# A change to a kernel

A Trainium2 kernel in raw Bass. Each change is traced through the code before it is run; then its result is given, and at the end why.

## The inputs

From the reference program:

~~~python
kernel_name = 'mk_adj_resnorm_d2_adj_r2_696db3'
~~~

The reference program's inputs, by name, type and shape:

~~~text
x: float32 [128, 128, 256]
adj: float32 [128, 128]
L0_gnn_weight: float32 [256, 256]
L0_gnn_bias: float32 [256]
L1_gnn_w3_w: float32 [256, 512]
L1_gnn_w3_b: float32 [256]
L1_gnn_u3_w: float32 [256, 256]
L1_gnn_u3_b: float32 [256]
L1_gnn_w4_w: float32 [256, 512]
L1_gnn_w4_b: float32 [256]
L1_gnn_w5_w: float32 [256, 512]
L1_gnn_w5_b: float32 [256]
L1_gnn_u5_w: float32 [256, 256]
L1_gnn_u5_b: float32 [256]
~~~

## The kernel

This version passes the check below. Parts that the changes do not touch are left out, as marked.

~~~python
from contextlib import ExitStack
import concourse.bass as bass
from concourse import mybir
F32 = mybir.dt.float32
F32R = mybir.dt.float32r
ALU = mybir.AluOpType
ACT = mybir.ActivationFunctionType
P = 128
G = 4
C = 2
Q = 32
BLOCKS = P // Q
STEPS = 3
EPS = 1e-5
def gnn_kernel(nc, x, adj_t, w0, b0, w3_t, w4_t, w5_t, u3_t, u5_t, biases, out):
    B, N, D = x.shape
    assert N == P and D == C * P and B % G == 0
    GROUPS = B // G
    COLS = G * N
    WIDE = C * COLS
    RUN = G * Q
    MOVED = 16 * BLOCKS
    X_RING = 4
    H_RING = 8
    NAT_RING = 8
    FOUR = 4
    ROUND = FOUR * STEPS
    SLOTS = GROUPS * STEPS
    def at(s):
        return FOUR * (s // ROUND) + s % FOUR, s % ROUND // FOUR
    def slot_of(g, t):
        return ROUND * (g // FOUR) + FOUR * t + g % FOUR
    def output_slot(g):
        return slot_of(g, STEPS - 1) + 1 + (0 if g >= GROUPS - FOUR else 2 * (g % FOUR))
    def group_at(s, offset):
        g, rest = divmod(s - offset, STEPS)
        return g if rest == 0 and FOUR <= g < GROUPS else None
    def output_at(s, offset):
        return [g for g in range(GROUPS) if output_slot(g) + offset == s]
    GRAPH, WEIGHTS, NORM = -12, -10, -9
    SUM_UP, RESULT, STORE = 1, 2, 3
    END = output_slot(GROUPS - 1) + STORE
    MOVES = []
# ... lines 44 to 48 left out
    x_groups = x.rearrange("(n b) m d -> n m b d", b=G)
    out_groups = out.rearrange("(n b) m d -> n m b d", b=G)
    with ExitStack() as ctx:
        def sb(name, shape, dt=F32):
            return ctx.enter_context(nc.sbuf_tensor(name, shape, dt))
        def sem(name):
            return ctx.enter_context(nc.semaphore(name))
        def some(n, make, name, *args):
            return [make(f"{name}_{'abcdefgh'[i]}", *args) for i in range(n)]
        def scratch(name):
            return nc.dram_tensor(name, [P, BLOCKS, C * RUN], F32, kind="Internal").ap()
# ... lines 60 to 65 left out
        minus_half, minus_one, eps = sb("minus_half", [P, G]), sb("minus_one", [P, G]), sb("eps", [P, G])
        w0_raw = sb("w0_raw", [P, C, D])
        w0_hi, w0_lo = sb("w0_hi", [P, C, D], F32R), sb("w0_lo", [P, C, D], F32R)
        NAMES = ("w4", "w5", "u3", "w3", "u5")
        gate_hi = {n: sb(f"{n}_hi", [P, C, D], F32R) for n in NAMES}
        gate_lo = {n: sb(f"{n}_lo", [P, C, D], F32R) for n in NAMES}
        x_in = some(X_RING, sb, "x_in", [P, G, D])
        ax_hi, ax_lo = sb("ax_hi", [P, C, COLS], F32R), sb("ax_lo", [P, C, COLS], F32R)
# ... lines 74 to 86 left out
        def as_weights(buffer):
            return buffer[:, :, :].rearrange("p b (k o) -> p (b k) o", o=D)
        w_raw = {"w3": as_weights(result[0]), "w4": as_weights(result[1]), "w5": as_weights(h_blocks[0])}
        u_raw = {"u3": as_weights(h_blocks[1])[:, 0:C, :], "u5": as_weights(h_blocks[1])[:, C:2 * C, :]}
        gate_raw = {**{n: w[:, 0:C, :] for n, w in w_raw.items()}, **u_raw}
# ... lines 92 to 95 left out
        h0_norm, out_norm = norm_buffers("h0"), norm_buffers("out")
        h0_scratch = scratch("h0_scratch")
        h_scratch, a_scratch = some(2, scratch, "h_scratch"), some(2, scratch, "a_scratch")
        def bank_pair(name):
            return ctx.enter_context(nc.psum_tensor(name, [P, C, COLS], F32))
        ps_r, ps_h, ps_a, ps_l = bank_pair("ps_r"), bank_pair("ps_h"), bank_pair("ps_a"), bank_pair("ps_l")
        def by_node(ps):
            return ps[:, :, :].rearrange("p c (b d) -> p (c b) d", d=D)
        def in_batches(h0):
            return h0[:, :, :, :].rearrange("p i c x -> p (i c x)").rearrange("p (b d) -> p b d", d=D)
        def first_banks(g):
            return (ps_a, ps_l, ps_h, ps_l)[g] if g < FOUR else ps_l
        def first_parts(g):
            return (nat_hi, nat_lo) if g in (1, 3) else (ax_hi, ax_lo)
        def chunks_first(tensor):
            return tensor[:, :, :, :].rearrange("p j c x -> p c j x")
        def in_quadrants(tensor):
            return tensor[:, :, :].rearrange("p c (j x) -> p c j x", j=BLOCKS)
        def rows_of(tensor, b):
            return tensor[:, :, :, b * Q:(b + 1) * Q].rearrange("p i c f -> p c i f")
        adj_in, w0_in, bias_in_s, gate_bias_in = sem("adj_in"), sem("w0_in"), sem("bias_in_s"), sem("gate_bias_in")
        gate_in = {n: sem(n + "_in") for n in NAMES}
        x_loaded, out_stored = some(X_RING, sem, "x_loaded"), some(2, sem, "out_stored")
        h0_written, h0_moved = sem("h0_written"), sem("h0_moved")
        h_written, h_moved = some(2, sem, "h_written"), some(2, sem, "h_moved")
        a_written, a_moved = some(2, sem, "a_written"), some(2, sem, "a_moved")
        adj_hi_ready, adj_ready = sem("adj_hi_ready"), sem("adj_ready")
        w0_hi_ready, w0_ready = sem("w0_hi_ready"), sem("w0_ready")
        gate_sum, gates_hi_ready, gates_ready = sem("gate_sum"), sem("gates_hi_ready"), sem("gates_ready")
        idle_ready = sem("idle_ready")
        biases_ready, norm_constants = sem("biases_ready"), sem("norm_constants")
        ax_done, y_done, a_done = sem("ax_done"), sem("y_done"), sem("a_done")
        u_done, r_done, z_done, h_done = sem("u_done"), sem("r_done"), sem("z_done"), sem("h_done")
        ax_hi_ready, nat_hi_ready, h_hi_ready = sem("ax_hi_ready"), sem("nat_hi_ready"), sem("h_hi_ready")
# ... lines 130 to 132 left out
        ax_lo_ready, nat_lo_ready, h_lo_ready = sem("ax_lo_ready"), sem("nat_lo_ready"), sem("h_lo_ready")
# ... lines 134 to 137 left out
        y_added, h0_stats, h0_var, rows_ready = sem("y_added"), sem("h0_stats"), sem("h0_var"), sem("rows_ready")
        res_added, out_stats, out_var = sem("res_added"), sem("out_stats"), sem("out_var")
        x_biased = sem("x_biased")
        h0_var_eps, h0_rstd, h0_mean, h0_shift = sem("h0_var_eps"), sem("h0_rstd"), sem("h0_mean"), sem("h0_shift")
# ... lines 142 to 145 left out
        def _(sp):
            def weights(w):
                return w.rearrange("(c p) o -> p c o", p=P)
            def load_gate(name, w):
                sp.dma_start(w_raw[name] if name in w_raw else u_raw[name], weights(w)).then_inc(gate_in[name], 16)
            def load(g):
                if g >= X_RING:
                    sp.wait_ge(h0_ready, g - X_RING + 1)
                sp.dma_start(x_in[g % X_RING][:, :, :], x_groups[g]).then_inc(x_loaded[g % X_RING], 16)
            def to_dram(dst, blocks, written):
                sp.dma_start(dst, blocks).then_inc(written, 16)
# ... lines 157 to 188 left out
            def write_h0(g):
                sp.wait_ge(h0_blocks_ready, g + 1)
                if g >= 1:
                    sp.wait_ge(h0_moved, g * MOVED)
                to_dram(h0_scratch, h0_blocks[:, :, :], h0_written)
# ... lines 194 to 198 left out
            def store(g):
                sp.wait_ge(out_ready, g + 1)
                sp.dma_start(out_groups[g], result[g % 2][:, :, :]).then_inc(out_stored[g % 2], 16)
            sp.dma_start(adjt[:, :], adj_t).then_inc(adj_in, 16)
            load(0)
            sp.dma_start(w0_raw[:, :, :], weights(w0)).then_inc(w0_in, 16)
            sp.dma_start(bias_row[:, :], b0.to_broadcast([P, D])).then_inc(bias_in_s, 16)
            load(1)
            load(2)
            load_gate("w4", w4_t)
            load(3)
            load_gate("w5", w5_t)
            load_gate("u3", u3_t)
            load_gate("w3", w3_t)
            load_gate("u5", u5_t)
            sp.dma_start(bias_in[:, :, :], biases).then_inc(gate_bias_in, 16)
# ... lines 215 to 238 left out
        def _(pe):
            def split_product(psum, name, hi, lo, start, stop, signal=None, wait=None, outputs=range(C)):
                w_hi, w_lo = gate_hi[name], gate_lo[name]
                for o in outputs:
                    for n, (w, v) in enumerate(((w_hi, hi), (w_lo, hi), (w_hi, lo))):
                        for c in range(C):
                            if wait is not None and o == 0:
                                wait(n, c)
                            mm = pe.matmul(psum[:, o, :], w[:, c, o * P:(o + 1) * P], v[:, c, :],
                                           start=start and n == 0 and c == 0, stop=stop and n == 2 and c == C - 1,
                                           skip_group_check=True)
                    if signal is not None:
                        mm.then_inc(signal, 1)
            def first_graph(g):
                banks = first_banks(g)
                pe.wait_ge(x_loaded[g % X_RING], (g // X_RING + 1) * 16)
                if g == FOUR - 1:
                    pe.wait_ge(y_added, 2)
                if g >= FOUR:
                    pe.wait_ge(y_added, g)
                for c in range(C):
                    for b in range(G):
                        mm = pe.matmul(banks[:, c, b * N:(b + 1) * N], x_in[g % X_RING][:, b, c * P:(c + 1) * P],
                                       adjt[:, :], start=True, stop=True)
                mm.then_inc(ax_done, 1)
            def first_weights(g):
                banks, (hi, lo) = first_banks(g), first_parts(g)
                pe.wait_ge(ax_lo_ready, g + 1)
                for b in range(G):
                    for c in range(C):
                        cols = slice(b * N, (b + 1) * N)
                        for n, (v, w) in enumerate(((hi, w0_hi), (hi, w0_lo), (lo, w0_hi))):
                            mm = pe.matmul(by_node(banks)[:, b, :], v[:, c, cols], w[:, c, :],
                                           start=n == 0 and c == 0, stop=n == 2 and c == C - 1,
                                           skip_group_check=True)
                mm.then_inc(y_done, 1)
            def graph_by_features(g):
                pe.wait_ge(h0_ready, g + 1)
                if g == 0:
                    pe.wait_ge(y_added, 1)
                else:
                    pe.wait_ge(a_lo_ready, g)
                rows = in_batches(h0_nat[FOUR + g])
                for c in range(C):
                    for b in range(G):
                        mm = pe.matmul(ps_a[:, c, :].rearrange("p (j b e) -> p j b e", b=G, e=Q)[:, :, b, :],
                                       rows[:, b, c * P:(c + 1) * P], adjt[:, :].rearrange("p (j e) -> p j e", e=Q),
                                       start=True, stop=True)
                mm.then_inc(a_done, 1)
            def graph(s):
                n = s - FOUR
                if n < 0:
                    graph_by_features(s)
                    return
                pe.wait_ge(nat_hi_ready, n + 1)
                if n >= 1:
                    pe.wait_ge(a_blocks_ready, n)
                else:
                    pe.wait_ge(a_lo_ready, FOUR)
                for c in range(C):
                    for k, (w, v) in enumerate(((adj_hi, nat_hi), (adj_lo, nat_hi), (adj_hi, nat_lo))):
                        if c == 0 and k == 2:
                            pe.wait_ge(nat_lo_ready, n + 1)
                        mm = pe.matmul(ps_a[:, c, :], w[:, :], v[:, c, :], start=k == 0, stop=k == 2,
                                       skip_group_check=True)
                mm.then_inc(a_done, 1)
            def state_product(s):
                def h_parts(k, c):
                    if (k, c) == (0, 0):
                        pe.wait_ge(h_hi_ready, s + 1)
                    if (k, c) == (2, 0):
                        pe.wait_ge(h_lo_ready, s + 1)
                if s == 0:
                    split_product(ps_r, "u3", h_hi, h_lo, False, True, r_done, h_parts)
                    return
                pe.wait_ge(z_ready, 2 * s)
                split_product(ps_r, "u3", h_hi, h_lo, True, False, None, h_parts, range(0, C - 1))
                split_product(ps_r, "u3", h_hi, h_lo, True, False, u_done, None, range(C - 1, C))
            def a_products(s):
                half = s % 2
                def a_parts(k, c):
                    if (k, c) == (0, 0):
                        pe.wait_ge(a_hi_ready, s + 1)
                    if (k, c) == (2, 0):
                        pe.wait_ge(a_lo_ready, s + 1)
                if s == 0:
                    pe.wait_ge(gates_ready, 1)
                    split_product(ps_r, "w4", a_hi[half], a_lo[half], True, False, None, a_parts)
                    pe.wait_ge(gates_ready, 2)
                    pe.wait_ge(y_added, 3)
                else:
                    split_product(ps_r, "w4", a_hi[half], a_lo[half], False, True, r_done, a_parts)
                    pe.wait_ge(hv_ready, 2 * s)
                split_product(ps_h, "w5", a_hi[half], a_lo[half], True, False)
            def gates(s):
                half = s % 2
                if s == 0:
                    pe.wait_ge(gates_ready, 4)
                for o in range(C):
                    pe.wait_ge(r_ready, 2 * s + o + 1)
                    split_product(ps_r, "w3", a_hi[half], a_lo[half], False, True, z_done, None, range(o, o + 1))
                def rh_parts(k, c):
                    if k == 0:
                        pe.wait_ge(rh_hi_ready, 2 * s + c + 1)
                    if k == 2:
                        pe.wait_ge(rh_lo_ready, 2 * s + c + 1)
                if s == 0:
                    pe.wait_ge(gates_ready, 5)
                split_product(ps_h, "u5", rh_hi, rh_lo, False, True, h_done, rh_parts)
            def first_layer(s):
                if (g := group_at(s, GRAPH)) is not None:
                    first_graph(g)
                if (g := group_at(s, WEIGHTS)) is not None:
                    first_weights(g)
            pe.wait_ge(idle_ready, 1)
            for _ in range(10):
                pe.matmul(ps_r[:, 0, 0:P], idle_in[:, :], idle_in[:, :], start=True, stop=True)
            pe.wait_ge(adj_in, 16)
            first_graph(0)
            first_graph(1)
            pe.wait_ge(w0_ready, 1)
            first_weights(0)
            first_graph(2)
            first_weights(1)
            first_weights(2)
            first_graph(3)
            graph(0)
            first_weights(3)
            a_products(0)
            graph(1)
            pe.wait_ge(gates_ready, 3)
            state_product(0)
            first_layer(0)
            gates(0)
            for s in range(1, SLOTS):
                if s + 1 < SLOTS:
                    if s + 1 == FOUR:
                        pe.wait_ge(adj_ready, 1)
                    graph(s + 1)
                state_product(s)
                first_layer(s)
                a_products(s)
                gates(s)
        @block.scalar
        def _(act):
            def copy(dst, src):
                return act.activation(dst, src, ACT.Copy)
            def first_graph_high(g):
                hi, _ = first_parts(g)
                act.wait_ge(ax_done, g + 1)
                if g >= FOUR:
                    act.wait_ge(y_done, g)
                elif g >= 2:
                    act.wait_ge(y_done, g - 1)
                copy(hi[:, :, :], first_banks(g)[:, :, :]).then_inc(ax_hi_ready, 1)
            def first_norm(g):
                act.wait_ge(h0_shift, g + 1)
                if FOUR <= g < 2 * FOUR:
                    act.wait_ge(a_done, g - FOUR + 1)
                    act.wait_ge(h0_blocks_ready, g - FOUR + 1)
                _, _, _, rstd, _, shift = h0_norm
                for b in range(G):
                    if g < FOUR:
                        nm = act.activation(in_batches(h0_nat[FOUR + g])[:, b, :], x_in[g % X_RING][:, b, :],
                                            ACT.Identity, bias=shift[:, b:b + 1], scale=rstd[:, b:b + 1])
                    else:
                        nm = act.activation(rows_of(h0_nat[g % NAT_RING], b),
                                            x_in[g % X_RING][:, b, :].rearrange("p (c i f) -> p c i f", c=C, f=Q),
                                            ACT.Identity, bias=shift[:, b:b + 1], scale=rstd[:, b:b + 1])
                nm.then_inc(h0_ready, 1)
            def first_rows(g):
                act.wait_ge(h0_ready, g + 1)
                for b in range(G):
                    cp = copy(rows_of(h0_nat[g], b), in_batches(h0_nat[FOUR + g])[:, b, :].rearrange(
                        "p (c i f) -> p c i f", c=C, f=Q))
                cp.then_inc(rows_ready, 1)
# ... lines 415 to 424 left out
            def node_high(s):
                n, (g, t) = s - FOUR, at(s)
                if n >= 1:
                    act.wait_ge(a_done, s)
                else:
                    act.wait_ge(y_done, FOUR)
                if t == 0:
                    act.wait_ge(h0_ready, g + 1)
                    src = h0_nat[g % NAT_RING]
                else:
                    m = nth_move[g, t - 1]
                    act.wait_ge(h_moved[m % 2], (m // 2 + 1) * MOVED)
                    src = h_landed[m % 2]
                copy(in_quadrants(nat_hi), chunks_first(src)).then_inc(nat_hi_ready, 1)
            def state_high(s):
                g, t = at(s)
                if s == 1:
                    act.wait_ge(r_done, 2)
                elif s > 1:
                    act.wait_ge(u_done, s - 1)
                if t == 0:
                    act.wait_ge(h0_moved, (g + 1) * MOVED)
                else:
                    act.wait_ge(h_ready, slot_of(g, t - 1) + 1)
                copy(in_quadrants(h_hi), chunks_first(h_t[g % H_RING])).then_inc(h_hi_ready, 1)
            def graph_high(s):
                n, half = s - FOUR, s % 2
                if s >= 2:
                    act.wait_ge(z_done, 2 * (s - 1))
                if n < 0:
                    act.wait_ge(a_done, s + 1)
                    copy(a_hi[half][:, :, :], ps_a[:, :, :]).then_inc(a_hi_ready, 1)
                else:
                    act.wait_ge(a_moved[n % 2], (n // 2 + 1) * MOVED)
                    copy(in_quadrants(a_hi[half]), chunks_first(a_landed)).then_inc(a_hi_ready, 1)
            def gate_high(name):
                copy(gate_hi[name][:, :, :], gate_raw[name]).then_inc(gates_hi_ready, 1)
            def reset_gate(s):
                for c in range(C):
                    act.wait_ge(r_done, 2 * s + c + 1)
                    act.activation(rh[:, c, :], ps_r[:, c, :], ACT.Sigmoid, bias=bias_r[:, c:c + 1]).then_inc(r_ready, 1)
            def reset_high(s):
                for c in range(C):
                    act.wait_ge(rh_ready, 2 * s + c + 1)
                    copy(rh_hi[:, c, :], rh[:, c, :]).then_inc(rh_hi_ready, 1)
# ... lines 470 to 475 left out
            def candidate(s, c):
                act.wait_ge(h_done, 2 * s + c + 1)
                act.activation(hv[:, c, :], ps_h[:, c, :], ACT.Tanh, bias=bias_h[:, c:c + 1]).then_inc(hv_ready, 1)
            act.wait_ge(w0_in, 16)
            copy(w0_hi[:, :, :], w0_raw[:, :, :]).then_inc(w0_hi_ready, 1)
            first_graph_high(0)
            act.wait_ge(adj_in, 16)
            copy(adj_hi[:, :], adjt[:, :]).then_inc(adj_hi_ready, 1)
            first_graph_high(1)
            first_graph_high(2)
            act.wait_ge(gate_sum, 1)
            gate_high("w4")
            first_norm(0)
            first_graph_high(3)
            graph_high(0)
            act.wait_ge(gate_sum, 2)
            gate_high("w5")
            first_norm(1)
            act.wait_ge(gate_in["u3"], 16)
            gate_high("u3")
            state_high(0)
            graph_high(1)
            act.wait_ge(gate_sum, 4)
            gate_high("w3")
            act.wait_ge(gate_in["u5"], 16)
            gate_high("u5")
            act.wait_ge(biases_ready, 1)
            for s in range(END + 1):
# ... lines 504 to 506 left out
                    node_high(s + 2)
                if 2 <= s + 1 < SLOTS:
                    state_high(s + 1)
                if (g := group_at(s, GRAPH)) is not None:
                    first_graph_high(g)
                if s < SLOTS:
                    reset_gate(s)
                    reset_high(s)
                if s == 0:
                    state_high(1)
                    first_norm(2)
                if 2 <= s + 1 < SLOTS:
                    graph_high(s + 1)
                if s == 1:
                    first_norm(3)
                if s < FOUR:
                    first_rows(s)
                if (g := group_at(s, NORM)) is not None:
                    first_norm(g)
                for g in output_at(s, RESULT):
# ... lines 527 to 531 left out
        def _(dve):
            def low_part(dst, full, hi):
                return dve.tensor_tensor(dst, full, hi.bitcast(F32), ALU.subtract)
            def statistics(norm, rows, measured, aggregated, g, consumed):
                sums, meanvar = norm[0], norm[1]
                for b in range(G):
                    st = dve.bn_stats(sums[:, b, :], rows(b))
                st.then_inc(measured, 1)
                if g >= 1:
                    dve.wait_ge(consumed, g)
                dve.wait_ge(measured, g + 1)
                for b in range(G):
                    mv = dve.bn_aggr(meanvar[:, b, :], sums[:, b, :])
                mv.then_inc(aggregated, 1)
            def first_graph_low(g):
                hi, lo = first_parts(g)
                dve.wait_ge(ax_hi_ready, g + 1)
                low_part(lo[:, :, :], first_banks(g)[:, :, :], hi[:, :, :]).then_inc(ax_lo_ready, 1)
            def first_sum(g):
                rows = x_in[g % X_RING]
                dve.wait_ge(y_done, g + 1)
                dve.wait_ge(x_biased, g + 1)
                dve.tensor_tensor(rows[:, :, :], by_node(first_banks(g)), rows[:, :, :], ALU.add).then_inc(y_added, 1)
                dve.wait_ge(y_added, g + 1)
                statistics(h0_norm, lambda b: rows[:, b, :], h0_stats, h0_var, g, h0_shift)
            def first_blocks(g):
                dve.wait_ge(h0_ready, g + 1)
                if g >= 1:
                    dve.wait_ge(h0_written, g * 16)
                if g < FOUR:
                    rows = in_batches(h0_nat[FOUR + g])
                    by_batch = h0_blocks[:, :, :].rearrange("p i (c b f) -> p b c i f", c=C, f=Q)
                    for b in range(G):
                        tr = dve.transpose(by_batch[:, b], rows[:, b, :].rearrange("p (c i f) -> p c i f", c=C, f=Q))
                else:
                    tr = dve.transpose(h0_blocks[:, :, :].rearrange("p i (x f) -> p (i x) f", f=Q),
                                       h0_nat[g % NAT_RING][:, :, :, :].rearrange("p i c (b f) -> p (i c b) f", f=Q))
                tr.then_inc(h0_blocks_ready, 1)
# ... lines 570 to 579 left out
            def graph_blocks(s):
                n = s - FOUR
                dve.wait_ge(a_done, s + 1)
                if n >= 1:
                    dve.wait_ge(a_written[(n - 1) % 2], ((n - 1) // 2 + 1) * 16)
                for c in range(C):
                    tr = dve.transpose(a_blocks[:, :, c, :].rearrange("p i (b e) -> p i b e", e=Q),
                                       ps_a[:, c, :].rearrange("p (i b f) -> p i b f", b=G, f=Q))
                tr.then_inc(a_blocks_ready, 1)
            def node_low(s):
                n, (g, t) = s - FOUR, at(s)
                src = h0_nat[g % NAT_RING] if t == 0 else h_landed[nth_move[g, t - 1] % 2]
                dve.wait_ge(nat_hi_ready, n + 1)
                low_part(in_quadrants(nat_lo), chunks_first(src), in_quadrants(nat_hi)).then_inc(nat_lo_ready, 1)
            def state_low(s):
                dve.wait_ge(h_hi_ready, s + 1)
                low_part(in_quadrants(h_lo), chunks_first(h_t[at(s)[0] % H_RING]),
                         in_quadrants(h_hi)).then_inc(h_lo_ready, 1)
            def graph_low(s):
                half = s % 2
                dve.wait_ge(a_hi_ready, s + 1)
                if s < FOUR:
                    low_part(a_lo[half][:, :, :], ps_a[:, :, :], a_hi[half][:, :, :]).then_inc(a_lo_ready, 1)
                else:
                    low_part(in_quadrants(a_lo[half]), chunks_first(a_landed),
                             in_quadrants(a_hi[half])).then_inc(a_lo_ready, 1)
            def reset(s):
                g, t = at(s)
                for c in range(C):
                    dve.wait_ge(r_ready, 2 * s + c + 1)
                    dve.tensor_tensor(in_quadrants(rh)[:, c], in_quadrants(rh)[:, c], h_t[g % H_RING][:, :, c, :],
                                      ALU.mult).then_inc(rh_ready, 1)
                for c in range(C):
                    dve.wait_ge(rh_hi_ready, 2 * s + c + 1)
                    low_part(rh_lo[:, c, :], rh[:, c, :], rh_hi[:, c, :]).then_inc(rh_lo_ready, 1)
# ... lines 615 to 629 left out
                dve.transpose(h_blocks[half][:, :, :].rearrange("p j (x f) -> p (j x) f", f=Q),
                              h_t[g % H_RING][:, :, :, :].rearrange("p j c (b e) -> p (j c b) e", e=Q)
                              ).then_inc(h_blocks_ready, 1)
            def gate_halves(name):
                dve.wait_ge(gate_in[name], 16)
                w = w_raw[name]
                dve.tensor_tensor(w[:, 0:C, :], w[:, 0:C, :], w[:, C:2 * C, :], ALU.add).then_inc(gate_sum, 1)
            def gate_low(name):
                dve.wait_ge(gates_hi_ready, NAMES.index(name) + 1)
                low_part(gate_lo[name][:, :, :], gate_raw[name], gate_hi[name][:, :, :]).then_inc(gates_ready, 1)
            dve.wait_ge(w0_hi_ready, 1)
            low_part(w0_lo[:, :, :], w0_raw[:, :, :], w0_hi[:, :, :]).then_inc(w0_ready, 1)
            first_graph_low(0)
            first_graph_low(1)
            first_sum(0)
            gate_halves("w4")
            first_graph_low(2)
            first_sum(1)
            gate_low("w4")
            gate_halves("w5")
            first_blocks(0)
            first_graph_low(3)
            graph_low(0)
            first_sum(2)
            gate_low("w5")
            first_blocks(1)
            gate_low("u3")
            state_low(0)
            graph_low(1)
            first_sum(3)
            gate_halves("w3")
            dve.wait_ge(gate_sum, 3)
            dve.tensor_tensor(gate_raw["w3"], gate_raw["w3"], gate_raw["w4"], ALU.subtract).then_inc(gate_sum, 1)
            dve.wait_ge(gate_bias_in, 16)
            dve.tensor_tensor(bias_z[:, :], bias_in[:, 0, :], bias_in[:, 3, :], ALU.add)
            dve.tensor_tensor(bias_r[:, :], bias_in[:, 1, :], bias_in[:, 3, :], ALU.add)
            dve.tensor_tensor(bias_h[:, :], bias_in[:, 2, :], bias_in[:, 4, :], ALU.add).then_inc(biases_ready, 1)
            gate_low("w3")
            gate_low("u5")
            for s in range(END + 1):
                if FOUR <= s + 1 < SLOTS:
                    graph_blocks(s + 1)
# ... lines 672 to 678 left out
                    node_low(s + 2)
                if s < SLOTS:
                    reset(s)
                if s + 1 < SLOTS:
                    state_low(s + 1)
                    if s >= 1:
                        graph_low(s + 1)
                if s in (0, 1):
                    first_blocks(s + 2)
                if s == 1:
                    dve.wait_ge(adj_hi_ready, 1)
                    low_part(adj_lo[:, :], adjt[:, :], adj_hi[:, :]).then_inc(adj_ready, 1)
                if (g := group_at(s, GRAPH)) is not None:
                    first_graph_low(g)
                if (g := group_at(s, WEIGHTS)) is not None:
                    first_sum(g)
# ... lines 695 to 699 left out
        def _(pool):
            pool.memset(idle_in[:, :], 0.0).then_inc(idle_ready, 1)
            pool.memset(minus_half[:, :], -0.5)
            pool.memset(minus_one[:, :], -1.0)
            pool.memset(eps[:, :], EPS).then_inc(norm_constants, 1)
            pool.wait_ge(norm_constants, 1)
            def add_bias(g):
                pool.wait_ge(ax_done, g + 1)
                if g == 0:
                    pool.wait_ge(bias_in_s, 16)
                pool.tensor_tensor(x_in[g % X_RING][:, :, :], x_in[g % X_RING][:, :, :],
                                   bias_row[:, :].unsqueeze(1).to_broadcast([P, G, D]), ALU.add).then_inc(x_biased, 1)
            def scale_and_shift(norm, g, var_ready, eps_added, rstd_ready, mean_ready, shift_ready, used):
                _, meanvar, var_eps, rstd, mean_rstd, shift = norm
                pool.wait_ge(var_ready, g + 1)
                if g >= 1:
                    pool.wait_ge(used, g)
                pool.tensor_tensor(var_eps[:, :], meanvar[:, :, 1], eps[:, :], ALU.add).then_inc(eps_added, 1)
                pool.wait_ge(eps_added, g + 1)
                pool.tensor_tensor(rstd[:, :], var_eps[:, :], minus_half[:, :], ALU.pow).then_inc(rstd_ready, 1)
                pool.wait_ge(rstd_ready, g + 1)
                pool.tensor_tensor(mean_rstd[:, :], meanvar[:, :, 0], rstd[:, :], ALU.mult).then_inc(mean_ready, 1)
                pool.wait_ge(mean_ready, g + 1)
                pool.tensor_tensor(shift[:, :], mean_rstd[:, :], minus_one[:, :], ALU.mult).then_inc(shift_ready, 1)
            def first_scale(g):
                scale_and_shift(h0_norm, g, h0_var, h0_var_eps, h0_rstd, h0_mean, h0_shift, h0_ready)
            add_bias(0)
            add_bias(1)
            first_scale(0)
            add_bias(2)
            first_scale(1)
            add_bias(3)
            first_scale(2)
            first_scale(3)
            for s in range(END + 1):
                if (g := group_at(s, GRAPH)) is not None:
                    add_bias(g)
                if (g := group_at(s, WEIGHTS)) is not None:
                    first_scale(g)
                for g in output_at(s, SUM_UP):
                    scale_and_shift(out_norm, g, out_var, out_var_eps, out_rstd, out_mean, out_shift, out_ready)
def kernel(x, adj, L0_gnn_weight, L0_gnn_bias, L1_gnn_w3_w, L1_gnn_w3_b, L1_gnn_u3_w, L1_gnn_u3_b, L1_gnn_w4_w,
# ... lines 742 to 745 left out
    def t(a):
        return np.ascontiguousarray(np.asarray(a).T)
# ... lines 748 to 761 left out
    args = [nc.dram_tensor(n, a.shape, mybir.dt.from_np(a.dtype), kind="ExternalInput").ap() for n, a in arrays.items()]
    out = nc.dram_tensor("out", arrays["x"].shape, F32, kind="ExternalOutput").ap()
# ... lines 764 to 767 left out
~~~

## The check

Each version is built for the chip and then run in the instruction-level simulator with its race detector on. The run must end, and the outputs must be finite and agree with the reference within bounds. A version can fail by a data race, a semaphore race, a deadlock, NaN or inf, wrong values, a read of memory that it has not written, or a refusal by the build. The simulator fills memory that was never written with NaN and refuses most reads of bytes that still belong to an earlier tile.

## Change 1, to the kernel above

~~~diff
--- before.py
+++ after.py
@@ -35,6 +35,10 @@
     def group_at(s, offset):
         g, rest = divmod(s - offset, STEPS)
         return g if rest == 0 and FOUR <= g < GROUPS else None
+    def graph_at(s):
+        return FOUR if s == 1 else group_at(s, GRAPH) if s > 0 else None
+    def after(g):
+        return g + 2
     def output_at(s, offset):
         return [g for g in range(GROUPS) if output_slot(g) + offset == s]
     GRAPH, WEIGHTS, NORM = -12, -10, -9
@@ -66,7 +70,7 @@
         minus_half, minus_one, eps = sb("minus_half", [P, G]), sb("minus_one", [P, G]), sb("eps", [P, G])
         w0_raw = sb("w0_raw", [P, C, D])
         w0_hi, w0_lo = sb("w0_hi", [P, C, D], F32R), sb("w0_lo", [P, C, D], F32R)
-        NAMES = ("w4", "w5", "u3", "w3", "u5")
+        NAMES = ("w4", "u3", "w5", "w3", "u5")
         gate_hi = {n: sb(f"{n}_hi", [P, C, D], F32R) for n in NAMES}
         gate_lo = {n: sb(f"{n}_lo", [P, C, D], F32R) for n in NAMES}
         x_in = some(X_RING, sb, "x_in", [P, G, D])
@@ -115,13 +119,15 @@
             return tensor[:, :, :, b * Q:(b + 1) * Q].rearrange("p i c f -> p c i f")
         adj_in, w0_in, bias_in_s, gate_bias_in = sem("adj_in"), sem("w0_in"), sem("bias_in_s"), sem("gate_bias_in")
         gate_in = {n: sem(n + "_in") for n in NAMES}
+        x_half = sem("x_half")
         x_loaded, out_stored = some(X_RING, sem, "x_loaded"), some(2, sem, "out_stored")
         h0_written, h0_moved = sem("h0_written"), sem("h0_moved")
         h_written, h_moved = some(2, sem, "h_written"), some(2, sem, "h_moved")
         a_written, a_moved = some(2, sem, "a_written"), some(2, sem, "a_moved")
         adj_hi_ready, adj_ready = sem("adj_hi_ready"), sem("adj_ready")
         w0_hi_ready, w0_ready = sem("w0_hi_ready"), sem("w0_ready")
-        gate_sum, gates_hi_ready, gates_ready = sem("gate_sum"), sem("gates_hi_ready"), sem("gates_ready")
+        gate_sum = {n: sem(n + "_sum") for n in ("w4", "w5", "w3")}
+        gates_hi_ready, gates_ready = sem("gates_hi_ready"), sem("gates_ready")
         idle_ready = sem("idle_ready")
         biases_ready, norm_constants = sem("biases_ready"), sem("norm_constants")
         ax_done, y_done, a_done = sem("ax_done"), sem("y_done"), sem("a_done")
@@ -200,15 +206,16 @@
                 sp.wait_ge(out_ready, g + 1)
                 sp.dma_start(out_groups[g], result[g % 2][:, :, :]).then_inc(out_stored[g % 2], 16)
             sp.dma_start(adjt[:, :], adj_t).then_inc(adj_in, 16)
-            load(0)
+            sp.dma_start(x_in[0][:, 0:G // 2, :], x_groups[0][:, 0:G // 2, :]).then_inc(x_half, 16)
             sp.dma_start(w0_raw[:, :, :], weights(w0)).then_inc(w0_in, 16)
+            sp.dma_start(x_in[0][:, G // 2:G, :], x_groups[0][:, G // 2:G, :]).then_inc(x_loaded[0], 16)
+            load(1)
             sp.dma_start(bias_row[:, :], b0.to_broadcast([P, D])).then_inc(bias_in_s, 16)
-            load(1)
             load(2)
             load_gate("w4", w4_t)
             load(3)
+            load_gate("u3", u3_t)
             load_gate("w5", w5_t)
-            load_gate("u3", u3_t)
             load_gate("w3", w3_t)
             load_gate("u5", u5_t)
             sp.dma_start(bias_in[:, :, :], biases).then_inc(gate_bias_in, 16)
@@ -249,22 +256,25 @@
                                            skip_group_check=True)
                     if signal is not None:
                         mm.then_inc(signal, 1)
-            def first_graph(g):
+            def first_graph(g, batches=range(G)):
                 banks = first_banks(g)
-                pe.wait_ge(x_loaded[g % X_RING], (g // X_RING + 1) * 16)
+                if (g, 0) == (0, batches[0]):
+                    pe.wait_ge(x_half, 16)
+                else:
+                    pe.wait_ge(x_loaded[g % X_RING], (g // X_RING + 1) * 16)
                 if g == FOUR - 1:
-                    pe.wait_ge(y_added, 2)
+                    pe.wait_ge(y_added, after(1))
                 if g >= FOUR:
-                    pe.wait_ge(y_added, g)
+                    pe.wait_ge(y_added, after(g - 1))
                 for c in range(C):
-                    for b in range(G):
+                    for b in batches:
                         mm = pe.matmul(banks[:, c, b * N:(b + 1) * N], x_in[g % X_RING][:, b, c * P:(c + 1) * P],
                                        adjt[:, :], start=True, stop=True)
                 mm.then_inc(ax_done, 1)
-            def first_weights(g):
+            def first_weights(g, batches=range(G)):
                 banks, (hi, lo) = first_banks(g), first_parts(g)
-                pe.wait_ge(ax_lo_ready, g + 1)
-                for b in range(G):
+                pe.wait_ge(ax_lo_ready, after(g) if batches[-1] == G - 1 else 1)
+                for b in batches:
                     for c in range(C):
                         cols = slice(b * N, (b + 1) * N)
                         for n, (v, w) in enumerate(((hi, w0_hi), (hi, w0_lo), (lo, w0_hi))):
@@ -275,7 +285,7 @@
             def graph_by_features(g):
                 pe.wait_ge(h0_ready, g + 1)
                 if g == 0:
-                    pe.wait_ge(y_added, 1)
+                    pe.wait_ge(y_added, after(0))
                 else:
                     pe.wait_ge(a_lo_ready, g)
                 rows = in_batches(h0_nat[FOUR + g])
@@ -314,7 +324,7 @@
                 pe.wait_ge(z_ready, 2 * s)
                 split_product(ps_r, "u3", h_hi, h_lo, True, False, None, h_parts, range(0, C - 1))
                 split_product(ps_r, "u3", h_hi, h_lo, True, False, u_done, None, range(C - 1, C))
-            def a_products(s):
+            def r_product(s):
                 half = s % 2
                 def a_parts(k, c):
                     if (k, c) == (0, 0):
@@ -324,10 +334,14 @@
                 if s == 0:
                     pe.wait_ge(gates_ready, 1)
                     split_product(ps_r, "w4", a_hi[half], a_lo[half], True, False, None, a_parts)
-                    pe.wait_ge(gates_ready, 2)
-                    pe.wait_ge(y_added, 3)
                 else:
                     split_product(ps_r, "w4", a_hi[half], a_lo[half], False, True, r_done, a_parts)
+            def candidate_product(s):
+                half = s % 2
+                if s == 0:
+                    pe.wait_ge(gates_ready, 3)
+                    pe.wait_ge(y_added, after(2))
+                else:
                     pe.wait_ge(hv_ready, 2 * s)
                 split_product(ps_h, "w5", a_hi[half], a_lo[half], True, False)
             def gates(s):
@@ -346,7 +360,7 @@
                     pe.wait_ge(gates_ready, 5)
                 split_product(ps_h, "u5", rh_hi, rh_lo, False, True, h_done, rh_parts)
             def first_layer(s):
-                if (g := group_at(s, GRAPH)) is not None:
+                if (g := graph_at(s)) is not None:
                     first_graph(g)
                 if (g := group_at(s, WEIGHTS)) is not None:
                     first_weights(g)
@@ -354,21 +368,23 @@
             for _ in range(10):
                 pe.matmul(ps_r[:, 0, 0:P], idle_in[:, :], idle_in[:, :], start=True, stop=True)
             pe.wait_ge(adj_in, 16)
-            first_graph(0)
+            first_graph(0, range(G // 2))
+            first_graph(0, range(G // 2, G))
+            pe.wait_ge(w0_ready, 1)
+            first_weights(0, range(G // 2))
+            first_weights(0, range(G // 2, G))
             first_graph(1)
-            pe.wait_ge(w0_ready, 1)
-            first_weights(0)
             first_graph(2)
             first_weights(1)
             first_weights(2)
+            graph(0)
             first_graph(3)
-            graph(0)
+            r_product(0)
             first_weights(3)
-            a_products(0)
+            pe.wait_ge(gates_ready, 2)
+            state_product(0)
             graph(1)
-            pe.wait_ge(gates_ready, 3)
-            state_product(0)
-            first_layer(0)
+            candidate_product(0)
             gates(0)
             for s in range(1, SLOTS):
                 if s + 1 < SLOTS:
@@ -377,19 +393,25 @@
                     graph(s + 1)
                 state_product(s)
                 first_layer(s)
-                a_products(s)
+                r_product(s)
+                candidate_product(s)
                 gates(s)
         @block.scalar
         def _(act):
             def copy(dst, src):
                 return act.activation(dst, src, ACT.Copy)
+            def first_half_high():
+                act.wait_ge(ax_done, 1)
+                copy(ax_hi[:, :, 0:COLS // 2], ps_a[:, :, 0:COLS // 2]).then_inc(ax_hi_ready, 1)
+                act.wait_ge(ax_done, 2)
+                copy(ax_hi[:, :, COLS // 2:COLS], ps_a[:, :, COLS // 2:COLS]).then_inc(ax_hi_ready, 1)
             def first_graph_high(g):
                 hi, _ = first_parts(g)
-                act.wait_ge(ax_done, g + 1)
+                act.wait_ge(ax_done, after(g))
                 if g >= FOUR:
-                    act.wait_ge(y_done, g)
+                    act.wait_ge(y_done, after(g - 1))
                 elif g >= 2:
-                    act.wait_ge(y_done, g - 1)
+                    act.wait_ge(y_done, after(g - 2))
                 copy(hi[:, :, :], first_banks(g)[:, :, :]).then_inc(ax_hi_ready, 1)
             def first_norm(g):
                 act.wait_ge(h0_shift, g + 1)
@@ -406,6 +428,7 @@
                                             x_in[g % X_RING][:, b, :].rearrange("p (c i f) -> p c i f", c=C, f=Q),
                                             ACT.Identity, bias=shift[:, b:b + 1], scale=rstd[:, b:b + 1])
                 nm.then_inc(h0_ready, 1)
+            ROWS = (2, 4, 6, 7)
             def first_rows(g):
                 act.wait_ge(h0_ready, g + 1)
                 for b in range(G):
@@ -427,7 +450,7 @@
                 if n >= 1:
                     act.wait_ge(a_done, s)
                 else:
-                    act.wait_ge(y_done, FOUR)
+                    act.wait_ge(y_done, after(FOUR - 1))
                 if t == 0:
                     act.wait_ge(h0_ready, g + 1)
                     src = h0_nat[g % NAT_RING]
@@ -478,24 +501,23 @@
                 act.activation(hv[:, c, :], ps_h[:, c, :], ACT.Tanh, bias=bias_h[:, c:c + 1]).then_inc(hv_ready, 1)
             act.wait_ge(w0_in, 16)
             copy(w0_hi[:, :, :], w0_raw[:, :, :]).then_inc(w0_hi_ready, 1)
-            first_graph_high(0)
+            first_half_high()
+            first_graph_high(1)
+            first_graph_high(2)
+            first_norm(0)
+            act.wait_ge(gate_sum["w4"], 1)
+            gate_high("w4")
+            act.wait_ge(gate_in["u3"], 16)
+            gate_high("u3")
             act.wait_ge(adj_in, 16)
             copy(adj_hi[:, :], adjt[:, :]).then_inc(adj_hi_ready, 1)
-            first_graph_high(1)
-            first_graph_high(2)
-            act.wait_ge(gate_sum, 1)
-            gate_high("w4")
-            first_norm(0)
+            graph_high(0)
             first_graph_high(3)
-            graph_high(0)
-            act.wait_ge(gate_sum, 2)
+            first_norm(1)
+            state_high(0)
+            act.wait_ge(gate_sum["w5"], 1)
             gate_high("w5")
-            first_norm(1)
-            act.wait_ge(gate_in["u3"], 16)
-            gate_high("u3")
-            state_high(0)
-            graph_high(1)
-            act.wait_ge(gate_sum, 4)
+            act.wait_ge(gate_sum["w3"], 2)
             gate_high("w3")
             act.wait_ge(gate_in["u5"], 16)
             gate_high("u5")
@@ -507,20 +529,20 @@
                     node_high(s + 2)
                 if 2 <= s + 1 < SLOTS:
                     state_high(s + 1)
-                if (g := group_at(s, GRAPH)) is not None:
+                if (g := graph_at(s)) is not None:
                     first_graph_high(g)
                 if s < SLOTS:
                     reset_gate(s)
                     reset_high(s)
+                if s + 1 < SLOTS:
+                    graph_high(s + 1)
                 if s == 0:
+                    first_norm(2)
                     state_high(1)
-                    first_norm(2)
-                if 2 <= s + 1 < SLOTS:
-                    graph_high(s + 1)
                 if s == 1:
                     first_norm(3)
-                if s < FOUR:
-                    first_rows(s)
+                if s in ROWS:
+                    first_rows(ROWS.index(s))
                 if (g := group_at(s, NORM)) is not None:
                     first_norm(g)
                 for g in output_at(s, RESULT):
@@ -532,9 +554,9 @@
         def _(dve):
             def low_part(dst, full, hi):
                 return dve.tensor_tensor(dst, full, hi.bitcast(F32), ALU.subtract)
-            def statistics(norm, rows, measured, aggregated, g, consumed):
+            def statistics(norm, rows, measured, aggregated, g, consumed, batches=range(G)):
                 sums, meanvar = norm[0], norm[1]
-                for b in range(G):
+                for b in batches:
                     st = dve.bn_stats(sums[:, b, :], rows(b))
                 st.then_inc(measured, 1)
                 if g >= 1:
@@ -543,16 +565,34 @@
                 for b in range(G):
                     mv = dve.bn_aggr(meanvar[:, b, :], sums[:, b, :])
                 mv.then_inc(aggregated, 1)
+            def first_half_low():
+                for n, cols in enumerate((slice(0, COLS // 2), slice(COLS // 2, COLS))):
+                    dve.wait_ge(ax_hi_ready, n + 1)
+                    low_part(ax_lo[:, :, cols], ps_a[:, :, cols], ax_hi[:, :, cols]).then_inc(ax_lo_ready, 1)
+            def first_half_sum():
+                rows, half = x_in[0], G // 2
+                dve.wait_ge(y_done, 1)
+                dve.wait_ge(x_biased, 1)
+                dve.tensor_tensor(rows[:, 0:half, :], by_node(ps_a)[:, 0:half, :], rows[:, 0:half, :],
+                                  ALU.add).then_inc(y_added, 1)
+                dve.wait_ge(y_added, 1)
+                for b in range(half):
+                    dve.bn_stats(h0_norm[0][:, b, :], rows[:, b, :])
+                dve.wait_ge(y_done, 2)
+                dve.tensor_tensor(rows[:, half:G, :], by_node(ps_a)[:, half:G, :], rows[:, half:G, :],
+                                  ALU.add).then_inc(y_added, 1)
+                dve.wait_ge(y_added, 2)
+                statistics(h0_norm, lambda b: rows[:, b, :], h0_stats, h0_var, 0, h0_shift, range(half, G))
             def first_graph_low(g):
                 hi, lo = first_parts(g)
-                dve.wait_ge(ax_hi_ready, g + 1)
+                dve.wait_ge(ax_hi_ready, after(g))
                 low_part(lo[:, :, :], first_banks(g)[:, :, :], hi[:, :, :]).then_inc(ax_lo_ready, 1)
             def first_sum(g):
                 rows = x_in[g % X_RING]
-                dve.wait_ge(y_done, g + 1)
+                dve.wait_ge(y_done, after(g))
                 dve.wait_ge(x_biased, g + 1)
                 dve.tensor_tensor(rows[:, :, :], by_node(first_banks(g)), rows[:, :, :], ALU.add).then_inc(y_added, 1)
-                dve.wait_ge(y_added, g + 1)
+                dve.wait_ge(y_added, after(g))
                 statistics(h0_norm, lambda b: rows[:, b, :], h0_stats, h0_var, g, h0_shift)
             def first_blocks(g):
                 dve.wait_ge(h0_ready, g + 1)
@@ -630,42 +670,34 @@
                 dve.transpose(h_blocks[half][:, :, :].rearrange("p j (x f) -> p (j x) f", f=Q),
                               h_t[g % H_RING][:, :, :, :].rearrange("p j c (b e) -> p (j c b) e", e=Q)
                               ).then_inc(h_blocks_ready, 1)
-            def gate_halves(name):
-                dve.wait_ge(gate_in[name], 16)
-                w = w_raw[name]
-                dve.tensor_tensor(w[:, 0:C, :], w[:, 0:C, :], w[:, C:2 * C, :], ALU.add).then_inc(gate_sum, 1)
             def gate_low(name):
                 dve.wait_ge(gates_hi_ready, NAMES.index(name) + 1)
                 low_part(gate_lo[name][:, :, :], gate_raw[name], gate_hi[name][:, :, :]).then_inc(gates_ready, 1)
             dve.wait_ge(w0_hi_ready, 1)
             low_part(w0_lo[:, :, :], w0_raw[:, :, :], w0_hi[:, :, :]).then_inc(w0_ready, 1)
-            first_graph_low(0)
+            first_half_low()
+            first_half_sum()
             first_graph_low(1)
-            first_sum(0)
-            gate_halves("w4")
+            dve.wait_ge(gate_in["w4"], 16)
+            dve.tensor_tensor(w_raw["w4"][:, 0:C, :], w_raw["w4"][:, 0:C, :], w_raw["w4"][:, C:2 * C, :],
+                              ALU.add).then_inc(gate_sum["w4"], 1)
             first_graph_low(2)
+            first_blocks(0)
+            gate_low("w4")
             first_sum(1)
-            gate_low("w4")
-            gate_halves("w5")
-            first_blocks(0)
+            gate_low("u3")
+            graph_low(0)
             first_graph_low(3)
-            graph_low(0)
             first_sum(2)
+            state_low(0)
             gate_low("w5")
-            first_blocks(1)
-            gate_low("u3")
-            state_low(0)
-            graph_low(1)
-            first_sum(3)
-            gate_halves("w3")
-            dve.wait_ge(gate_sum, 3)
-            dve.tensor_tensor(gate_raw["w3"], gate_raw["w3"], gate_raw["w4"], ALU.subtract).then_inc(gate_sum, 1)
+            gate_low("w3")
+            gate_low("u5")
             dve.wait_ge(gate_bias_in, 16)
             dve.tensor_tensor(bias_z[:, :], bias_in[:, 0, :], bias_in[:, 3, :], ALU.add)
             dve.tensor_tensor(bias_r[:, :], bias_in[:, 1, :], bias_in[:, 3, :], ALU.add)
             dve.tensor_tensor(bias_h[:, :], bias_in[:, 2, :], bias_in[:, 4, :], ALU.add).then_inc(biases_ready, 1)
-            gate_low("w3")
-            gate_low("u5")
+            first_blocks(1)
             for s in range(END + 1):
                 if FOUR <= s + 1 < SLOTS:
                     graph_blocks(s + 1)
@@ -679,16 +711,19 @@
                     node_low(s + 2)
                 if s < SLOTS:
                     reset(s)
-                if s + 1 < SLOTS:
+                if s == 0:
+                    graph_low(1)
+                    first_sum(3)
+                    state_low(1)
+                elif s + 1 < SLOTS:
                     state_low(s + 1)
-                    if s >= 1:
-                        graph_low(s + 1)
+                    graph_low(s + 1)
                 if s in (0, 1):
                     first_blocks(s + 2)
                 if s == 1:
                     dve.wait_ge(adj_hi_ready, 1)
                     low_part(adj_lo[:, :], adjt[:, :], adj_hi[:, :]).then_inc(adj_ready, 1)
-                if (g := group_at(s, GRAPH)) is not None:
+                if (g := graph_at(s)) is not None:
                     first_graph_low(g)
                 if (g := group_at(s, WEIGHTS)) is not None:
                     first_sum(g)
@@ -704,7 +739,7 @@
             pool.memset(eps[:, :], EPS).then_inc(norm_constants, 1)
             pool.wait_ge(norm_constants, 1)
             def add_bias(g):
-                pool.wait_ge(ax_done, g + 1)
+                pool.wait_ge(ax_done, after(g))
                 if g == 0:
                     pool.wait_ge(bias_in_s, 16)
                 pool.tensor_tensor(x_in[g % X_RING][:, :, :], x_in[g % X_RING][:, :, :],
@@ -723,16 +758,25 @@
                 pool.tensor_tensor(shift[:, :], mean_rstd[:, :], minus_one[:, :], ALU.mult).then_inc(shift_ready, 1)
             def first_scale(g):
                 scale_and_shift(h0_norm, g, h0_var, h0_var_eps, h0_rstd, h0_mean, h0_shift, h0_ready)
+            def add_halves(name):
+                pool.wait_ge(gate_in[name], 16)
+                w = w_raw[name]
+                pool.tensor_tensor(w[:, 0:C, :], w[:, 0:C, :], w[:, C:2 * C, :], ALU.add).then_inc(gate_sum[name], 1)
             add_bias(0)
+            first_scale(0)
             add_bias(1)
-            first_scale(0)
             add_bias(2)
+            add_halves("w5")
             first_scale(1)
+            add_halves("w3")
+            pool.wait_ge(gate_sum["w4"], 1)
+            pool.wait_ge(gate_sum["w3"], 1)
+            pool.tensor_tensor(gate_raw["w3"], gate_raw["w3"], gate_raw["w4"], ALU.subtract).then_inc(gate_sum["w3"], 1)
             add_bias(3)
             first_scale(2)
             first_scale(3)
             for s in range(END + 1):
-                if (g := group_at(s, GRAPH)) is not None:
+                if (g := graph_at(s)) is not None:
                     add_bias(g)
                 if (g := group_at(s, WEIGHTS)) is not None:
                     first_scale(g)
~~~

### Trace

1. Hunks in order.
   - `graph_at` and `after(g) = g + 2` are new. `NAMES` is reordered to w4, u3, w5, w3, u5.
   - New semaphore `x_half`; `gate_sum` becomes three semaphores.
   - SP loads x group 0 in two DMAs and reorders the later loads.
   - PE: `first_graph` and `first_weights` take `batches`. `a_products` splits into `r_product` and `candidate_product`. The prologue is reordered.
   - ACT: `first_half_high` on `ps_a` and `ax_hi`; prologue and first loop trips reordered; `ROWS` delays `first_rows`.
   - DVE: `first_half_low`, `first_half_sum` and `statistics(batches)` on `ps_a`, `ax_lo`, `x_in[0]` and the norm sums.
   - Pool: takes over the w5 and w3 half sums and the w3-w4 difference.

2. Loads. `x_half` rises to 16 for batches 0 and 1 of `x_in[0]`, and `x_loaded[0]` rises to 16 for batches 2 and 3. `if (g, 0) == (0, batches[0])` is true only for g=0 with batches starting at 0, and that call waits on `x_half`. The second call has `batches[0]` = 2 and waits on `x_loaded[0]` >= 16. For g=4 the wait is 32, which load(4)'s 16 completes. Each DMA owns its count, so no wait here can be met by another transfer's share.

3. Counts. Group 0 now increments `ax_done`, `ax_hi_ready`, `ax_lo_ready`, `y_done` and `y_added` twice, and every later group once. After group g each stands at g + 2, which is `after(g)`. `first_graph(3)` waits `y_added` >= 3, reached by `first_sum(1)`. `first_graph_high(2)` waits `y_done` >= 2, both halves of group 0. `first_graph(4)` waits `y_added` >= 5, reached by `first_sum(3)`. The arithmetic agrees everywhere in print.

4. Is the `ps_a` layout compatible with halves? `ps_a` is `[P, 2, 512]` in F32, so index c is one 2 KiB bank. `first_graph` writes `banks[:, c, b * N:(b + 1) * N]` for both c. Batches 0 and 1 therefore fill columns 0:256 of both banks, and batches 2 and 3 fill 256:512 of both banks. `first_weights` writes `by_node(banks)[:, b, :]`, with `by_node` = `"p c (b d) -> p (c b) d"` and d=256. Batch 0 lands in bank 0 columns 0:256, batch 1 in bank 0 columns 256:512, batch 2 in bank 1 columns 0:256, and batch 3 in bank 1 columns 256:512.
   The two layouts split differently: the graph halves split columns, the weight halves split banks. The first weight half thus overwrites bank 0 columns 256:512, which hold the c=0 chunk of graph batches 2 and 3.

5. Who has read those bytes before the overwrite? The readers are ACT `copy(ax_hi[:, :, COLS // 2:COLS], ps_a[:, :, COLS // 2:COLS])` and DVE `low_part(ax_lo[:, :, cols], ps_a[:, :, cols], ...)` for the second slice. The writer waits `pe.wait_ge(ax_lo_ready, after(g) if batches[-1] == G - 1 else 1)`. For `range(2)`, `batches[-1]` is 1, so the threshold is 1.
   `ax_lo_ready` = 1 is the first trip of `first_half_low`, which needs only `ax_hi_ready` >= 1. The second trip waits `ax_hi_ready` >= 2, reads the second half, and only then gives 2. Could `w0_ready` cover it? DVE raises that before `first_half_low`. `adj_in` and `x_loaded` come from DMAs. No wait on PE before batch 1's matmuls follows either read of the second half. The write and both reads are unordered.

6. A second conflict in the same place: after the first `first_graph` half, `ax_done` is 1 and ACT starts reading `ps_a[:, :, 0:256]`, in both banks. PE's next call waits only for `x_loaded[0]` and writes columns 256:512 of the same two banks on all 128 partitions. The Trainium skill's PSUM page says collisions go by bank and 32-partition quadrant, whatever the columns, and that two engines must be guarded by semaphore there. Nothing on PE waits for ACT's first read. The same holds for DVE's first low read against this half.

7. Would the values differ as well? If batch 1 overwrites before the second copy, `ax_hi` for batches 2 and 3 gets product data. That is a consequence of step 5, and on a schedule where the reads happen early the values are right. The missing order is present on every schedule.

8. Does a deadlock come earlier? Group 0: PE finishes both graph halves, ACT and DVE produce the parts, both weight halves follow, and `first_half_sum` needs `x_biased` 1, for which Pool waits `ax_done` >= 2 and the bias load. Pool's `first_scale(0)` then gets `h0_var` 1, and ACT's `first_norm(0)` gives `h0_ready` 1, enough for PE `graph(0)` and DVE `first_blocks(0)`. `first_graph_high(2)` on ACT needs `ax_done` 4 and `y_done` 2.
   Next, `graph_low(0)` follows `graph_high(0)`, which follows gate_high of w4 and u3; their gate_lows need nothing later. `first_sum(1)` needs `y_done` 3. `first_sum(2)` needs `y_done` 4 from `first_weights(2)`, issued before `graph(0)`. `candidate_product(0)` waits `y_added` >= 4, met by it. No printed cycle closes; `write_a`, `read_h0` and parts of the loops are left out.

9. Gate sums. w4's half sum on DVE gives `gate_sum["w4"]` = 1. Pool's w3 sum gives 1, then after both waits the difference gives 2, and ACT waits for 2. `gate_raw["w4"]` is only read after its sum. `gates_ready` thresholds 1, 2, 3, 4, 5 match w4, u3, w5, w3, u5. Pool touches only SBUF here, with legal operands.

10. The reordered rows: `first_rows` for 0, 1, 2, 3 run at s = 2, 4, 6, 7 on ACT. `first_norm(4)`, which reuses `h0_nat[4]`, is at s = 3; g=5 at 6, g=6 at 9 and g=7 at 12. Row 0 at s=2 precedes 3, and row 1 at s=4 precedes 6, so no slot is overwritten before its copy is issued. The left-out consumers of `rows_ready` cannot be judged.

11. Weighing: counts, gate sums and the prologue order hold in print. The split of `ps_a` does not. PE's batch 1 weights overwrite bank 0 columns 256:512 while ACT and DVE reads of them are unordered (step 5), and PE and ACT share banks even earlier (step 6). Both are absences of order on any schedule, in the first microseconds of the run, so the race detector is expected to meet them before any value is compared. The forecast is a data race on `ps_a`.

Verdict before the run: it fails with a data race (chance of passing: 4 in 100).

### Result

The version failed with a data race.

~~~text
PsumBankConflict: PSUM bank conflict (core 0): Activation READ(ps_a) and the earlier PE WRITE(ps_a) both use PSUM bank 4, partitions 0-31, and nothing orders them: the earlier instruction is PE instruction #16 and engine Activation is only synchronized with PE instructions through #14.
Prior Instruction I-2174 :  PE Matmult out=[dt.float32@ps_a_set+384:[[1024, 128], [1, 128]]] in=[dt.float32@adjt_set:[[128, 128], [1, 128]], dt.float32@x_in_a_set+768:[[1024, 128], [1, 128]]] start_tensor_calc=True stop_tensor_calc=True tile_size=(128, 128) tile_position=(0, 0) 
Current Instruction I-11077 : ACT Activation wait:S[ax_done]>=1 out=[dt.float32r@ax_hi_set:[[1024, 128], [512, 2], [1, 256]]] in=[dt.float32@ps_a_set:[[1024, 128], [512, 2], [1, 256]], 0, 1, 0] func=ActivationFunctionType.Copy  update:S[ax_hi_ready]++1
~~~

## Trying a fix

Step 6 found this: I-2174, PE #16, writes batch 3 at `ps_a` +384; I-11077 reads bank 4 under `ax_done` >= 1, ordered only through #14. One bank per graph half cures it, and step 5's overwrite too, without an extra wait.

~~~diff
--- before.py
+++ after.py
@@ -269,5 +269,6 @@
                 for c in range(C):
                     for b in batches:
-                        mm = pe.matmul(banks[:, c, b * N:(b + 1) * N], x_in[g % X_RING][:, b, c * P:(c + 1) * P],
+                        bank, col = (c, b) if g else (b // (G // 2), c * (G // 2) + b % (G // 2))
+                        mm = pe.matmul(banks[:, bank, col * N:(col + 1) * N], x_in[g % X_RING][:, b, c * P:(c + 1) * P],
                                        adjt[:, :], start=True, stop=True)
                 mm.then_inc(ax_done, 1)
@@ -403,7 +404,7 @@
             def first_half_high():
                 act.wait_ge(ax_done, 1)
-                copy(ax_hi[:, :, 0:COLS // 2], ps_a[:, :, 0:COLS // 2]).then_inc(ax_hi_ready, 1)
+                copy(ax_hi[:, :, 0:COLS // 2], ps_a[:, 0, :].rearrange("p (c x) -> p c x", c=C)).then_inc(ax_hi_ready, 1)
                 act.wait_ge(ax_done, 2)
-                copy(ax_hi[:, :, COLS // 2:COLS], ps_a[:, :, COLS // 2:COLS]).then_inc(ax_hi_ready, 1)
+                copy(ax_hi[:, :, COLS // 2:COLS], ps_a[:, 1, :].rearrange("p (c x) -> p c x", c=C)).then_inc(ax_hi_ready, 1)
             def first_graph_high(g):
                 hi, _ = first_parts(g)
@@ -569,5 +570,6 @@
                 for n, cols in enumerate((slice(0, COLS // 2), slice(COLS // 2, COLS))):
                     dve.wait_ge(ax_hi_ready, n + 1)
-                    low_part(ax_lo[:, :, cols], ps_a[:, :, cols], ax_hi[:, :, cols]).then_inc(ax_lo_ready, 1)
+                    low_part(ax_lo[:, :, cols], ps_a[:, n, :].rearrange("p (c x) -> p c x", c=C),
+                             ax_hi[:, :, cols]).then_inc(ax_lo_ready, 1)
             def first_half_sum():
                 rows, half = x_in[0], G // 2
~~~

Graph half n and weight half n of group 0 now share bank n of `ps_a`. PE fills bank 1 while bank 0 is read, and rewrites bank n only after `ax_lo_ready` reaches n + 1. `ax_hi` and `ax_lo` keep their layout, and no count or buffer changes. The risk is a second fault behind the first, likely in the reordered prologue or the left-out SP loop; the printed waits show none. Chance of passing: 86 in 100.

The patched version passed the check.

The run confirms that one bank of `ps_a` per half of group 0 removes the conflict, and that no fault which the check reports is left; the patched version was not run on a chip. The patch cures the fault. It adds no wait and keeps the split and its overlap. The forecast's risk in the left-out SP loop was a guess, which the pass does not bear out.

## Why change 1 failed

The deciding rule is the Trainium skill's PSUM page: two engines may not access one bank and 32-partition quadrant at once, disjoint columns included. Before the change, one `ax_done` after all of group 0's graph matmuls, and weights that waited for the complete low part, protected `ps_a`. A chip would be harmed where the accesses overlap: the page reports an error, and colliding reads mostly get wrong data.

The trace in hindsight. Step 6 decided it: its first pair is the one that the run reported. Step 5 named a second fault, the overwrite of bank 0 columns 256:512, which the run stopped too early to test. The patched version lacks it as well: each weight half overwrites only the bank whose graph half was already read, under `ax_lo_ready` 1 or 2. Its pass settles in the simulator the counts, deadlock and gate sums of steps 3, 8 and 9, since it keeps those lines. Step 10 could not judge the consumers of `rows_ready`, which are not printed; the check found no fault with them.

To carry over. When a PSUM result is split into halves so that two engines can work on different halves at once, map each half's writes and reads to banks and 32-partition quadrants, for every layout the buffer is viewed in, since disjoint columns of one bank and quadrant still collide.
